# Graph convolution, graph attention and relational layers over pairs of graphs

A Trainium2 kernel in raw Bass, and a series of changes to it. Each change is traced through the code, then its result is given.

The kernel runs six passes over the pairs of graphs: two `digcn`, two `attention` and two `relational`, each taking its input from one DRAM buffer and writing the next; four of them also add a residual from a buffer that `RESIDUAL` names. Within a pass every engine walks the same steps, and in step s it works on pairs s, s - 1, s - 2 and so on, with two buffers, chosen by parity, for many of the tiles. PE transposes and multiplies into the eight PSUM banks, ACT and DVE split operands into a high and a low part and empty the banks, Pool does the small scale arithmetic, and SP and ACT issue the DMAs. Order between engines comes only from semaphores: `upto(p, t)` gives the count that a `Count` semaphore has once pair t of pass p is done, and `Loads` counts 16 per DMA on one semaphore per buffer. PSUM banks are reused within a step, so each rewrite needs a wait that covers every earlier reader.

## The inputs

The reference program's inputs, by name, type and shape:

~~~text
x: float32 [128, 64, 384]
adj: float32 [128, 64, 64]
L0_gnn_Wl: float32 [2, 384, 384]
L0_gnn_bl: float32 [2, 384]
L0_gnn_Ws: float32 [2, 384, 384]
L0_gnn_bs: float32 [2, 384]
L0_gnn_Wr: float32 [2, 384, 384]
L0_gnn_br: float32 [2, 384]
L0_gnn_ln_w: float32 [2, 384]
L0_gnn_ln_b: float32 [2, 384]
L1_gnn_Wq: float32 [384, 384]
L1_gnn_Wk: float32 [384, 384]
L1_gnn_Wv: float32 [384, 384]
L1_gnn_bv: float32 [384]
L1_gnn_Wo: float32 [384, 384]
L1_gnn_bo: float32 [384]
L2_gnn_Wq: float32 [384, 384]
L2_gnn_bq: float32 [384]
L2_gnn_Wk: float32 [384, 384]
L2_gnn_bk: float32 [384]
L2_gnn_Wv: float32 [384, 384]
L2_gnn_bv: float32 [384]
L2_gnn_beta: float32 []
L3_gnn_W_left: float32 [2, 384, 384]
L3_gnn_W_right: float32 [2, 384, 384]
L3_gnn_W_lin: float32 [2, 384, 384]
L3_gnn_b_lin: float32 [2, 384]
L3_gnn_ln_a: float32 [2, 384]
L3_gnn_ln_b: float32 [2, 384]
~~~

## The kernel

This version passes the check below. Parts that the changes do not touch are left out, as marked.

~~~python
import concourse.bass as bass
from concourse import mybir
from contextlib import ExitStack
import numpy as np
def four_graph_layers(nc, x, adj, adj_t, weights, vectors, beta, out):
    fp32 = mybir.dt.float32
    fp32r = mybir.dt.float32r
    ALU = mybir.AluOpType
    ACT = mybir.ActivationFunctionType
    AX = mybir.AxisListType
    GRAPHS, N, D = x.shape
    P = 2 * N
    PAIRS = GRAPHS // 2
    C = D // P
    HEADS, HD = 12, 32
    HPC = P // HD
    VS = HD + 2
    NEG = -1.0e30
    MASKED = -9.0e15
    TEMPER = float(D) ** 0.5
    SCALE = {2: float(D) ** -0.5, 3: float(HD) ** -0.5}
    DIGCN, ATTN, REL = (0, 1), (2, 3), (4, 5)
    ALL = DIGCN + ATTN + REL
    MATS = [(0, 3), (3, 3), (6, 4), (10, 3), (13, 3), (16, 3)]
    VECS = [(0, 5), (5, 5), (10, 2), (12, 3), (15, 3), (18, 3)]
    LAG = 4
# ... lines 27 to 30 left out
    with ctx:
        def sb(name, shape, dt=fp32):
            return ctx.enter_context(nc.sbuf_tensor(name, shape, dt))
        def dram(name):
            return nc.dram_tensor(name, (PAIRS, P, D), fp32, kind="Internal").ap()
        h0, x1, x2, x3, h3 = (dram(n) for n in ("h0", "x1", "x2", "x3", "h3"))
        SOURCE = [x_t, h0, x1, x2, x3, h3]
        RESIDUAL = [None, x_t, x1, x2, None, x3]
        TARGET = [h0, x1, x2, x3, h3, out_t]
# ... lines 40 to 106 left out
        bank = ctx.enter_context(nc.psum_tensor("bank", [P, 8, 512], fp32))
        MIX_BANK, Q_BANK, K_BANK, V_BANK, T_BANK = 3, 4, 5, 6, 7
        xt_ps = bank[:, T_BANK, 0:D]
        class Count:
            def __init__(self, name, passes):
                self.sem = ctx.enter_context(nc.semaphore(name))
                self.passes = passes
            def upto(self, p, t):
                return self.sem, t + (self.passes.index(p) * PAIRS + 1)
        class Loads:
            def __init__(self, name, passes, n=1):
                self.sems = [ctx.enter_context(nc.semaphore(f"{name}{b}")) for b in range(2)]
                self.passes, self.n = passes, n
            def upto(self, p, t, b):
                done = self.passes.index(p) * (PAIRS // 2)
                return self.sems[b], (t - b) * (8 * self.n) + 16 * self.n * (done + 1)
# ... lines 123 to 128 left out
        weights_in = [ctx.enter_context(nc.semaphore(f"weights_in{k}")) for k in range(2)]
        vectors_in = ctx.enter_context(nc.semaphore("vectors_in"))
        small_in = ctx.enter_context(nc.semaphore("small_in"))
        weights_hi = ctx.enter_context(nc.semaphore("weights_hi"))
        weights_lo = ctx.enter_context(nc.semaphore("weights_lo"))
        const_step = ctx.enter_context(nc.semaphore("const_step"))
        constants = ctx.enter_context(nc.semaphore("constants"))
        pass_done = ctx.enter_context(nc.semaphore("pass_done"))
        pool_waits = ctx.enter_context(nc.semaphore("pool_waits"))
        dve_waits = ctx.enter_context(nc.semaphore("dve_waits"))
        sp_waits = ctx.enter_context(nc.semaphore("sp_waits"))
# ... lines 140 to 142 left out
        GRAPH = DIGCN + REL
# ... lines 144 to 206 left out
        NORMED = (1, 2, 3, 5)
# ... lines 208 to 214 left out
        def past(t, n):
            return not isinstance(t, int) or t >= n
        def before_last(t):
            return not isinstance(t, int) or t + 1 < PAIRS
        def over_pairs(eng, body):
# ... lines 220 to 232 left out
        def _(sp):
# ... lines 234 to 246 left out
            for p in ALL:
                if p:
                    end_pass(sp, p - 1, 0)
                def body(s, b, live, p=p):
                    if isinstance(s, int) and p + 1 < len(ALL):
                        if 1 <= s <= MATS[p + 1][1]:
                            load_matrix(MATS[p + 1][0] + s - 1)
                        if s == 5:
                            load_vectors(p + 1)
                    if live(0):
                        if past(s, 2):
                            sp.wait_ge(*xt_ready.upto(p, s - 2)).then_inc(sp_waits, 1)
                        sp.dma_start(x_in[:, b], SOURCE[p][s]).then_inc(x_loaded.sems[b], 16)
                    t, o = s - 1, 1 - b
                    if live(1) and p in GRAPH:
                        if past(t, 2):
                            sp.wait_ge(*delta_ready.upto(p, t - 2)).then_inc(sp_waits, 1)
                            if p in REL:
                                sp.wait_ge(*umask_ready.upto(p, t - 2)).then_inc(sp_waits, 1)
                        for g in range(2):
                            half = slice(g * N, g * N + N)
                            sp.dma_start(edges[half, o, half], adj_c[t, half]
                                         ).then_inc(edges_loaded.sems[o], 16)
                            if p in REL:
                                sp.dma_start(edges_t[half, o, half], adj_t[t, half]
                                             ).then_inc(edges_t_loaded.sems[o], 16)
                    if live(1) and p in ATTN:
                        if past(t, 2):
                            sp.wait_ge(*addend_ready.upto(p, t - 2)).then_inc(sp_waits, 1)
                        sp.dma_start(edges_c[:, o], adj_c[t]).then_inc(edges_c_loaded.sems[o], 16)
                    if live(2) and p in NORMED:
                        t = s - 2
                        if past(t, 2):
                            if p == 2:
                                sp.wait_ge(*res_biased.upto(p, t - 2)).then_inc(sp_waits, 1)
                            else:
                                sp.wait_ge(*z_ready.upto(p, t - 2)).then_inc(sp_waits, 1)
                        sp.dma_start(res[:, b], RESIDUAL[p][t]).then_inc(res_loaded.sems[b], 16)
                over_pairs(sp, body)
            end_pass(sp, ALL[-1], 0)
        @block.tensor
        def _(pe):
            def three(outp, l_hi, l_lo, r_hi, r_lo):
                last = None
                for c in range(C):
                    for k, (l, r) in enumerate(((l_hi, r_hi), (l_hi, r_lo), (l_lo, r_hi))):
                        last = nc.tensor.matmul(outp, l(c), r(c), start=(c == 0 and k == 0),
                                                stop=(c == C - 1 and k == 2))
                return last
            def transpose_x(p, t, b):
                pe.wait_ge(*x_loaded.upto(p, t, b))
                if past(t, 1):
                    pe.wait_ge(*xt_lo_ready.upto(p, t - 1))
                for c in range(C):
                    last = nc.tensor.transpose(xt_ps[:, c * P:(c + 1) * P],
                                               x_in[:, b, c * P:(c + 1) * P], ident[:, :])
                last.then_inc(xt_ready.sem, 1)
            def token_major(outp, p, m, b, src_hi=xt_hi, src_lo=xt_lo):
                w = p % 2
                return three(outp, lambda c: src_hi[:, b, c], lambda c: src_lo[:, b, c],
                             lambda c: w_hi[:, w, m, c], lambda c: w_lo[:, w, m, c])
            def digcn(p):
                def body(s, b, live):
                    o = 1 - b
                    if live(1):
                        t = s - 1
                        pe.wait_ge(*xt_plain_ready.upto(p, t))
                        if past(t, 1):
                            pe.wait_ge(*logits_ready.upto(p, t - 1))
                        for c in range(C):
                            cols = plain[:, o, c * P:(c + 1) * P]
                            last = nc.tensor.matmul(bank[:, Q_BANK, 0:P], cols, cols,
                                                    start=(c == 0), stop=(c == C - 1))
                        last.then_inc(u_ready.sem, 1)
                        pe.wait_ge(*xt_lo_ready.upto(p, t))
                    if live(2):
                        context(p, s - 2, b)
                    for m in range(2):
                        if live(1):
                            value(p, s - 1, o, m)
                    if live(0):
                        transpose_x(p, s, b)
                    if live(1):
                        value(p, s - 1, o, 2)
                        transpose_delta(p, s - 1, o)
                over_pairs(pe, body)
            def value(p, t, b, m):
                if past(t, 1):
                    pe.wait_ge(*value_kept[m].upto(p, t - 1))
                token_major(bank[:, m, 0:D], p, m, b).then_inc(value_ready[m].sem, 1)
            def transpose_delta(p, t, b):
                pe.wait_ge(*delta_ready.upto(p, t))
                if past(t, 1):
                    pe.wait_ge(*delta_parts_ready.upto(p, t - 1))
                nc.tensor.transpose(bank[:, K_BANK, 0:P], delta[:, b], ident[:, :]
                                    ).then_inc(delta_t_ready.sem, 1)
            def context(p, t, b):
                pe.wait_ge(*delta_parts_ready.upto(p, t))
                parts = 3 if p in DIGCN else 1
                for m in range(parts):
                    pe.wait_ge(*value_kept[m].upto(p, t))
                if past(t, 1):
                    pe.wait_ge(*normed.upto(p, t - 1))
                for m in range(parts):
                    left = delta3[:, b, m] if p in DIGCN else delta_t[:, b]
                    last = nc.tensor.matmul(bank[:, V_BANK, 0:D], left, values[:, b, m * D:(m + 1) * D],
                                            start=(m == 0), stop=(m == parts - 1))
                last.then_inc(ctx_ready.sem, 1)
            def attention(p):
                def qkv(t, b):
                    pe.wait_ge(*xt_lo_ready.upto(p, t))
                    if past(t, 2):
                        pe.wait_ge(*heads_ready.upto(p, t - 2))
                    token_major(bank[:, Q_BANK, 0:D], p, 0, b).then_inc(q_ready.sem, 1)
                    token_major(bank[:, K_BANK, 0:D], p, 1, b).then_inc(k_ready.sem, 1)
                    if p == 2 and past(t, 3):
                        pe.wait_ge(*z_ready.upto(p, t - 3))
                    elif past(t, 1):
                        pe.wait_ge(*v_kept.upto(p, t - 1))
                    token_major(bank[:, V_BANK, 0:D], p, 2, b).then_inc(v_ready.sem, 1)
                def transpose_qk(t):
                    for bk, slot, kept, ready in ((Q_BANK, 0, q_kept, qt_ready), (K_BANK, 1, k_kept, kt_ready)):
                        pe.wait_ge(*kept.upto(p, t))
                        for c in range(C):
                            last = nc.tensor.transpose(bank[:, bk, c * P:(c + 1) * P],
                                                       plain[:, slot, c * P:(c + 1) * P], ident[:, :])
                        last.then_inc(ready.sem, 1)
                def transpose_probs(t):
                    pe.wait_ge(*probs_ready.upto(p, t))
                    for c in range(C):
                        for r in range(HPC):
                            last = nc.tensor.transpose(bank[:, c, r * P:(r + 1) * P], probs[:, c * HPC + r],
                                                       ident[:, :])
                        last.then_inc(probs_t_ready[c].sem, 1)
                def mix(t, b):
                    pe.wait_ge(*v_kept.upto(p, t))
                    for c in range(C):
                        pe.wait_ge(*probs_t_kept[c].upto(p, t))
                        if before_last(t) and c == 1:
                            pe.wait_ge(*q_lo_ready.upto(p, t + 1))
                        if before_last(t) and c == 2:
                            pe.wait_ge(*kb_lo_ready.upto(p, t + 1))
                        for r in range(HPC):
                            h = c * HPC + r
                            last = nc.tensor.matmul(bank[:, MIX_BANK + c, r * P:(r + 1) * P],
                                                    probs_t[:, b, h], v_aug[:, b, h * VS:h * VS + P],
                                                    start=True, stop=True)
                    last.then_inc(mixed_ready.sem, 1)
                def score(t):
                    pe.wait_ge(*q_lo_ready.upto(p, t))
                    pe.wait_ge(*kb_lo_ready.upto(p, t))
                    for c in range(C):
                        if past(t, 1):
                            pe.wait_ge(*probs_t_kept[c].upto(p, t - 1))
                        for k, (l, r) in enumerate(((q_hi, kb_hi), (q_hi, kb_lo), (q_lo, kb_hi))):
                            last = nc.tensor.matmul(bank[:, c, :], l[:, c], r[:, c].rearrange("p r j -> p (r j)"),
                                                    start=(k == 0), stop=(k == 2))
                    last.then_inc(scores_ready.sem, 1)
                def project(t, b):
                    pe.wait_ge(*ht_lo_ready.upto(p, t))
                    if before_last(t + 1):
                        pe.wait_ge(*v_kept.upto(p, t + 2))
                    token_major(bank[:, V_BANK, 0:D], p, 3, b, ht_hi, ht_lo).then_inc(proj_ready.sem, 1)
                def transpose_heads(t):
                    pe.wait_ge(*heads_ready.upto(p, t))
                    if before_last(t) and (before_last(t + 1)):
                        pe.wait_ge(*xt_lo_ready.upto(p, t + 2))
                    for c in range(C):
                        last = nc.tensor.transpose(xt_ps[:, c * P:(c + 1) * P], heads[:, c * P:(c + 1) * P],
                                                   ident[:, :])
                    last.then_inc(ht_ready.sem, 1)
                def body(s, b, live):
                    o = 1 - b
                    if live(1):
                        qkv(s - 1, o)
                        transpose_qk(s - 1)
                    if live(2):
                        transpose_probs(s - 2)
                        mix(s - 2, b)
                    if live(0):
                        if p == 2 and past(s, 3):
                            pe.wait_ge(*ht_lo_ready.upto(p, s - 3))
                        transpose_x(p, s, b)
                    if live(1):
                        score(s - 1)
                    if live(3) and p == 2:
                        project(s - 3, o)
                    if live(2) and p == 2:
                        transpose_heads(s - 2)
                over_pairs(pe, body)
            def relational(p):
                def body(s, b, live):
# ... lines 439 to 446 left out
                    if live(2):
# ... lines 448 to 451 left out
                        three(bank[:, Q_BANK, 0:2 * P],
                              lambda c: xt_hi[:, b, c], lambda c: xt_lo[:, b, c],
                              lambda c: m_hi[:, b, c], lambda c: m_lo[:, b, c]).then_inc(u_ready.sem, 1)
                    if live(1):
# ... lines 456 to 481 left out
                (digcn if p in DIGCN else attention if p in ATTN else relational)(p)
        @block.scalar
        def _(act):
            def take_hi(p, t, b):
                act.wait_ge(*xt_ready.upto(p, t))
                if past(t, 2):
                    if p in DIGCN:
                        act.wait_ge(*value_ready[2].upto(p, t - 2))
                    elif p in ATTN:
                        act.wait_ge(*v_ready.upto(p, t - 2))
                    else:
                        act.wait_ge(*u_ready.upto(p, t - 2))
                if p in DIGCN:
                    nc.scalar.activation(plain[:, b], xt_ps, ACT.Copy).then_inc(xt_plain_ready.sem, 1)
                nc.scalar.activation(xt_hi[:, b].rearrange("p c i -> p (c i)"), xt_ps, ACT.Copy
                                     ).then_inc(xt_hi_ready.sem, 1)
            def split_head(p, s):
                if isinstance(s, int) and p + 1 < len(ALL) and 1 <= s <= MATS[p + 1][1]:
                    take_weights(p + 1, s - 1)
            def take_weights(p, k):
                m = MATS[p][0] + k
                act.wait_ge(weights_in[m % 2], 16 * (m // 2 + 1))
                nc.scalar.activation(w_hi[:, p % 2, k], w_raw[:, m % 2], ACT.Copy).then_inc(weights_hi, 1)
            def store(p, t, b):
                act.wait_ge(*fin_ready.upto(p, t))
                act.dma_start(TARGET[p][t], fin[:, b]).then_inc(stored.sems[b], 16)
            def finish(p, t, b):
                if past(t, 2):
                    act.wait_ge(*stored.upto(p, t - 2, b))
                if p in NORMED:
                    act.wait_ge(*zln_shift.upto(p, t))
                    act.wait_ge(*z_mean.upto(p, t))
# ... lines 514 to 530 left out
            def normalise(p, t, b):
                act.wait_ge(*ln_shift.upto(p, t))
                act.wait_ge(*ctx_ready.upto(p, t))
                if past(t, 2):
                    act.wait_ge(*gained.upto(p, t - 2))
                nc.scalar.activation(y[:, b], bank[:, V_BANK, 0:D], ACT.Identity, bias=ln[:, b, 7:8],
                                     scale=ln[:, b, 6:7]).then_inc(normed.sem, 1)
            def digcn(p):
                def body(s, b, live):
                    o = 1 - b
                    if live(4):
                        store(p, s - 4, b)
                    if live(1):
                        exponentials(p, s - 1, o)
                    if live(3):
                        finish(p, s - 3, o)
                    if live(0):
                        take_hi(p, s, b)
                    if live(2):
                        normalise(p, s - 2, b)
                    split_head(p, s)
                over_pairs(act, body)
            def attention(p):
                def keep_qk(t):
                    for slot, (ready, kept, bk) in enumerate(((q_ready, q_kept, Q_BANK), (k_ready, k_kept, K_BANK))):
                        act.wait_ge(*ready.upto(p, t))
                        if past(t, 1):
                            act.wait_ge(*kt_ready.upto(p, t - 1))
                        nc.scalar.activation(plain[:, slot], bank[:, bk, 0:D], ACT.Copy).then_inc(kept.sem, 1)
                def exponentials_of_heads(t):
                    act.wait_ge(*shifted_ready.upto(p, t))
# ... lines 562 to 567 left out
                def take_qk(t):
                    act.wait_ge(*qt_ready.upto(p, t))
                    if past(t, 1):
                        act.wait_ge(*scores_ready.upto(p, t - 1))
                    nc.scalar.activation(q_hi.rearrange("p c i -> p (c i)"), bank[:, Q_BANK, 0:D], ACT.Copy
                                         ).then_inc(q_hi_ready.sem, 1)
                    act.wait_ge(*kt_ready.upto(p, t))
                    for r in range(HPC):
                        rows = slice(r * HD, (r + 1) * HD)
                        last = nc.scalar.activation(kb_hi[rows, :, r],
                                                    bank[rows, K_BANK, 0:D].rearrange("p (c j) -> p c j", c=C),
                                                    ACT.Copy)
                    last.then_inc(kb_hi_ready.sem, 1)
                def keep_probs_t(t, b):
                    for c in range(C):
# ... lines 583 to 585 left out
                        nc.scalar.activation(
                            probs_t[:, b, c * HPC:(c + 1) * HPC].rearrange("p h i -> p (h i)"),
                            bank[:, c, :], ACT.Copy).then_inc(probs_t_kept[c].sem, 1)
                def take_heads(t, b):
                    act.wait_ge(*ht_ready.upto(p, t))
                    if past(t, 2):
                        act.wait_ge(*proj_ready.upto(p, t - 2))
                    nc.scalar.activation(ht_hi[:, b].rearrange("p c i -> p (c i)"), xt_ps, ACT.Copy
                                         ).then_inc(ht_hi_ready.sem, 1)
                def body(s, b, live):
                    o = 1 - b
                    if live(4):
                        store(p, s - 4, b)
                    if live(1) and p == 2:
                        keep_qk(s - 1)
                    if live(2):
                        exponentials_of_heads(s - 2)
                    if live(1):
                        take_qk(s - 1)
                    if live(2):
                        keep_probs_t(s - 2, b)
                    if live(3) and p == 3:
                        finish(p, s - 3, o)
                    if live(0):
                        take_hi(p, s, b)
                    if live(3) and p == 2:
                        finish(p, s - 3, o)
                    if live(2) and p == 2:
                        take_heads(s - 2, b)
                    split_head(p, s)
                over_pairs(act, body)
            def relational(p):
                def body(s, b, live):
# ... lines 619 to 640 left out
                    if live(1):
# ... lines 642 to 645 left out
                        nc.scalar.activation(m_hi[:, o].rearrange("p c i -> p (c i)"),
                                             bank[:, 0:2, :].rearrange("p k i -> p (k i)")[:, 0:2 * D],
                                             ACT.Copy).then_inc(m_hi_ready.sem, 1)
                    if live(3):
                        finish(p, s - 3, o)
# ... lines 651 to 661 left out
        def _(dve):
            def take_lo(p, t, b):
                dve.wait_ge(*xt_hi_ready.upto(p, t))
                nc.vector.tensor_tensor(xt_lo[:, b].rearrange("p c i -> p (c i)"), xt_ps,
                                        xt_hi[:, b].rearrange("p c i -> p (c i)").bitcast(fp32),
                                        ALU.subtract).then_inc(xt_lo_ready.sem, 1)
            def take_weights(p, k):
                m = MATS[p][0] + k
                dve.wait_ge(weights_hi, m + 1)
                nc.vector.tensor_tensor(w_lo[:, p % 2, k], w_raw[:, m % 2], w_hi[:, p % 2, k].bitcast(fp32),
                                        ALU.subtract).then_inc(weights_lo, 1)
            def split_tail(p, s):
                if isinstance(s, int) and p + 1 < len(ALL) and 1 <= s <= MATS[p + 1][1]:
                    take_weights(p + 1, s - 1)
# ... lines 676 to 701 left out
            def z_moments(p, t, b):
                dve.wait_ge(*z_ready.upto(p, t))
                nc.vector.bn_stats(zstats[:, b], z[:, b]).then_inc(z_stats.sem, 1)
                dve.wait_ge(*z_stats.upto(p, t))
                if past(t, 2):
                    dve.wait_ge(*zln_shift.upto(p, t - 2)).then_inc(dve_waits, 1)
                nc.vector.bn_aggr(zmv[:, b], zstats[:, b]).then_inc(z_mean.sem, 1)
            def residual(p, t, b):
                dve.wait_ge(*offset.upto(p, t))
                dve.wait_ge(*res_loaded.upto(p, t, b))
                if past(t, 2):
                    dve.wait_ge(*fin_ready.upto(p, t - 2))
                nc.vector.scalar_tensor_tensor(out=z[:, b], in0=y_b[:, b], scalar=0.0, in1=res[:, b],
                                               op0=ALU.max, op1=ALU.add).then_inc(z_ready.sem, 1)
                z_moments(p, t, b)
            def keep_value(p, t, b, m, bk, bias):
# ... lines 718 to 723 left out
                def body(s, b, live):
                    o = 1 - b
                    if live(1):
                        t = s - 1
                        dve.wait_ge(*u_ready.upto(p, t))
                        if past(t, 2):
                            dve.wait_ge(*exp_ready.upto(p, t - 2)).then_inc(dve_waits, 1)
                        nc.vector.tensor_tensor_reduce(
                            out=logits[:, o], in0=bank[:, Q_BANK, 0:P], in1=other_graph[:, :],
                            scale=-1.0 / TEMPER, scalar=3.0e38, op0=ALU.add, op1=ALU.min,
                            accum_out=low[:, o]).then_inc(logits_ready.sem, 1)
                        mask_and_sum(p, t, o)
                    if live(2):
                        ctx_moments(p, s - 2, b)
                    for m in range(2):
                        if live(1):
                            keep_value(p, s - 1, o, m, m, m)
                    if live(0):
                        take_lo(p, s, b)
                    if live(1):
                        t = s - 1
                        keep_value(p, t, o, 2, 2, 2)
                        dve.wait_ge(*delta_t_ready.upto(p, t))
                        if past(t, 2):
                            dve.wait_ge(*ctx_ready.upto(p, t - 2))
                        nc.vector.tensor_tensor(delta3[:, o],
                                                bank[:, K_BANK, 0:P].unsqueeze(1).broadcast_to([P, 3, P]),
                                                split3[:, :, :], ALU.mult).then_inc(delta_parts_ready.sem, 1)
                    if live(2) and p in NORMED:
                        residual(p, s - 2, b)
                    split_tail(p, s)
                over_pairs(dve, body)
            def attention(p):
# ... lines 757 to 763 left out
                def keep_v(t, b):
# ... lines 765 to 767 left out
                    nc.vector.tensor_tensor(
                        v_aug[:, b, 0:HEADS * VS].rearrange("p (h d) -> p h d", h=HEADS)[:, :, 0:HD],
                        bank[:, V_BANK, 0:D].rearrange("p (h d) -> p h d", h=HEADS),
                        vec[:, p % 2, 0].rearrange("p (h d) -> p h d", h=HEADS), ALU.add
                    ).then_inc(v_kept.sem, 1)
                def largest(t, b):
                    dve.wait_ge(*scores_kept.upto(p, t))
# ... lines 775 to 781 left out
                def take_qk(t):
# ... lines 783 to 787 left out
                    for r in range(HPC):
                        rows = slice(r * HD, (r + 1) * HD)
                        last = nc.vector.tensor_tensor(kb_lo[rows, :, r],
                                                       bank[rows, K_BANK, 0:D].rearrange("p (c j) -> p c j", c=C),
                                                       kb_hi[rows, :, r].bitcast(fp32), ALU.subtract)
                    last.then_inc(kb_lo_ready.sem, 1)
                def divide(t, b):
                    mixed = bank[:, MIX_BANK:MIX_BANK + C, :].rearrange("p c (r x) -> p (c r) x", x=P)
# ... lines 796 to 807 left out
                    elif past(t, 1):
                        dve.wait_ge(*z_ready.upto(p, t - 1))
                    nc.vector.tensor_tensor(heads[:, :].rearrange("p (h d) -> p h d", h=HEADS),
                                            mixed[:, :, 0:HD],
                                            factor[:, b].unsqueeze(2).broadcast_to([P, HEADS, HD]),
                                            ALU.mult).then_inc(heads_ready.sem, 1)
                def keep_scores(t, b):
                    dve.wait_ge(*scores_ready.upto(p, t))
# ... lines 816 to 826 left out
                def body(s, b, live):
                    o = 1 - b
                    if live(2) and p == 2:
                        largest(s - 2, b)
                    if live(1):
                        if p == 3:
                            keep_qk(s - 1)
                        keep_v(s - 1, o)
                        take_qk(s - 1)
                    if live(3) and p == 3:
                        z_moments(p, s - 3, o)
                    if live(2):
                        divide(s - 2, b)
                    if live(0):
                        take_lo(p, s, b)
                    if live(1):
                        keep_scores(s - 1, o)
                    if live(3) and p == 2:
                        t = s - 3
                        dve.wait_ge(*proj_ready.upto(p, t))
                        dve.wait_ge(*res_biased.upto(p, t))
                        if past(t, 2):
                            dve.wait_ge(*fin_ready.upto(p, t - 2))
                        nc.vector.tensor_tensor(z[:, o], bank[:, V_BANK, 0:D], y[:, o], ALU.add
                                                ).then_inc(z_ready.sem, 1)
                        z_moments(p, t, o)
                    if live(2) and p == 2:
                        t = s - 2
                        dve.wait_ge(*ht_hi_ready.upto(p, t))
                        nc.vector.tensor_tensor(ht_lo[:, b].rearrange("p c i -> p (c i)"), xt_ps,
                                                ht_hi[:, b].rearrange("p c i -> p (c i)").bitcast(fp32),
                                                ALU.subtract).then_inc(ht_lo_ready.sem, 1)
                    split_tail(p, s)
                over_pairs(dve, body)
            def relational(p):
                def body(s, b, live):
                    o = 1 - b
                    if live(2):
                        t = s - 2
                        dve.wait_ge(*u_ready.upto(p, t))
                        dve.wait_ge(*umask_ready.upto(p, t))
                        if past(t, 2):
                            dve.wait_ge(*logits_ready.upto(p, t - 2))
                        nc.vector.tensor_tensor(masked_u[:, b],
                                                bank[:, Q_BANK, 0:2 * P].rearrange("p (m j) -> p m j", m=2),
                                                umask[:, b], ALU.mult).then_inc(masked_u_ready.sem, 1)
                        dve.wait_ge(*masked_u_ready.upto(p, t))
                        if past(t, 2):
                            dve.wait_ge(*exp_ready.upto(p, t - 2))
                        nc.vector.tensor_tensor(logits[:, b], masked_u[:, b, 0], masked_u[:, b, 1], ALU.add
                                                ).then_inc(logits_ready.sem, 1)
                        mask_and_sum(p, t, b)
                    if live(1):
                        keep_value(p, s - 1, o, 0, 2, 0)
                    if live(0):
                        take_lo(p, s, b)
                    if live(3) and p in NORMED:
                        residual(p, s - 3, o)
                    if live(1):
                        t = s - 1
                        dve.wait_ge(*m_hi_ready.upto(p, t))
                        nc.vector.tensor_tensor(m_lo[:, o].rearrange("p c i -> p (c i)"),
                                                bank[:, 0:2, :].rearrange("p k i -> p (k i)")[:, 0:2 * D],
                                                m_hi[:, o].rearrange("p c i -> p (c i)").bitcast(fp32),
                                                ALU.subtract).then_inc(m_lo_ready.sem, 1)
                    if live(2):
                        ctx_moments(p, s - 2, b)
                    split_tail(p, s)
                over_pairs(dve, body)
            for k in range(MATS[0][1]):
                take_weights(0, k)
            dve.wait_ge(constants, 1)
            for p in ALL:
                if p:
                    end_pass(dve, p - 1, 0)
                dve.wait_ge(vectors_in, 16 * (p + 1))
                (digcn if p in DIGCN else attention if p in ATTN else relational)(p)
        @block.gpsimd
        def _(pool):
# ... lines 906 to 934 left out
            nc.gpsimd.tensor_scalar(beta_scaled[:, :], beta_col[:, :], 1.0 / SCALE[3], None, ALU.mult
                                    ).then_inc(constants, 1)
            def z_scale(p, t, b):
                pool.wait_ge(*z_mean.upto(p, t))
                if past(t, 2):
                    pool.wait_ge(*fin_ready.upto(p, t - 2)).then_inc(pool_waits, 1)
                nc.gpsimd.tensor_scalar(zln[:, b, 0:1], zmv[:, b, 1:2], 1e-5, None, ALU.add
                                        ).then_inc(zln_step.sem, 1)
                pool.wait_ge(*zln_step.upto(p, t))
                nc.gpsimd.tensor_tensor(zln[:, b, 1:2], zln[:, b, 0:1], minus_half[:, :], ALU.pow
                                        ).then_inc(zln_scale.sem, 1)
                pool.wait_ge(*zln_scale.upto(p, t)).then_inc(pool_waits, 1)
                nc.gpsimd.tensor_scalar(zln[:, b, 2:3], zmv[:, b, 0:1], zln[:, b, 1:2], -1.0, ALU.mult, ALU.mult
                                        ).then_inc(zln_shift.sem, 1)
            def ctx_scale(p, t, b):
                pool.wait_ge(*ctx_mean.upto(p, t))
                pool.wait_ge(*rinv_ready.upto(p, t))
                if past(t, 2):
                    pool.wait_ge(*normed.upto(p, t - 2)).then_inc(pool_waits, 1)
                mean, var, r = mv[:, b, 0:1], mv[:, b, 1:2], rinv[:, b]
                at = [ln[:, b, k:k + 1] for k in range(8)]
                if p in DIGCN:
                    nc.gpsimd.tensor_scalar(at[0], var, r, r, ALU.mult, ALU.mult).then_inc(ln_step[0].sem, 1)
                    pool.wait_ge(*ln_step[0].upto(p, t)).then_inc(pool_waits, 1)
                    nc.gpsimd.tensor_scalar(at[1], at[0], 1e-12, None, ALU.add).then_inc(ln_step[1].sem, 1)
                    pool.wait_ge(*ln_step[1].upto(p, t))
                    nc.gpsimd.tensor_tensor(at[2], at[1], minus_half[:, :], ALU.pow).then_inc(ln_step[2].sem, 1)
                    pool.wait_ge(*ln_step[2].upto(p, t)).then_inc(pool_waits, 1)
                    inv = at[2]
                else:
                    nc.gpsimd.tensor_scalar(at[0], var, float(D) / (D - 1), None, ALU.mult
                                            ).then_inc(ln_step[0].sem, 1)
                    pool.wait_ge(*ln_step[0].upto(p, t))
                    nc.gpsimd.tensor_tensor(at[1], at[0], plus_half[:, :], ALU.pow).then_inc(ln_step[1].sem, 1)
                    pool.wait_ge(*ln_step[1].upto(p, t)).then_inc(pool_waits, 1)
                    nc.gpsimd.tensor_scalar(at[2], at[1], r, None, ALU.mult).then_inc(ln_step[2].sem, 1)
                    pool.wait_ge(*ln_step[2].upto(p, t)).then_inc(pool_waits, 1)
                    nc.gpsimd.tensor_scalar(at[3], at[2], 1e-3, None, ALU.add).then_inc(ln_extra[0].sem, 1)
                    pool.wait_ge(*ln_extra[0].upto(p, t))
                    nc.gpsimd.tensor_tensor(at[4], at[3], minus_one[:, :], ALU.pow).then_inc(ln_extra[1].sem, 1)
                    pool.wait_ge(*ln_extra[1].upto(p, t)).then_inc(pool_waits, 1)
                    inv = at[4]
                nc.gpsimd.tensor_scalar(at[6], inv, r, None, ALU.mult).then_inc(ln_scale.sem, 1)
                pool.wait_ge(*ln_scale.upto(p, t)).then_inc(pool_waits, 1)
                nc.gpsimd.tensor_scalar(at[7], mean, at[6], -1.0, ALU.mult, ALU.mult).then_inc(ln_shift.sem, 1)
            def gain_and_offset(p, t, b):
                g_row, b_row = VECS[p][1] - 2, VECS[p][1] - 1
                pool.wait_ge(*normed.upto(p, t))
                nc.gpsimd.tensor_tensor(y_g[:, b], y[:, b], vec[:, p % 2, g_row], ALU.mult
                                        ).then_inc(gained.sem, 1)
                pool.wait_ge(*gained.upto(p, t))
                if past(t, 2):
                    if p in NORMED:
                        pool.wait_ge(*z_ready.upto(p, t - 2))
                    else:
                        pool.wait_ge(*fin_ready.upto(p, t - 2))
                nc.gpsimd.tensor_tensor(y_b[:, b], y_g[:, b], vec[:, p % 2, b_row], ALU.add
                                        ).then_inc(offset.sem, 1)
            def digcn(p):
                def body(s, b, live):
                    if live(3) and p in NORMED:
                        z_scale(p, s - 3, 1 - b)
                    if live(2):
                        ctx_scale(p, s - 2, b)
                        gain_and_offset(p, s - 2, b)
                over_pairs(pool, body)
            def relational(p):
                def body(s, b, live):
                    o = 1 - b
                    if live(1):
                        t = s - 1
                        pool.wait_ge(*edges_loaded.upto(p, t, o))
                        pool.wait_ge(*edges_t_loaded.upto(p, t, o))
                        if past(t, 2):
                            pool.wait_ge(*masked_u_ready.upto(p, t - 2))
                        nc.gpsimd.tensor_tensor(umask[:, o, 0], edges[:, o], triangle[:, 0], ALU.mult
                                                ).then_inc(umask_low_ready.sem, 1)
                        pool.wait_ge(*umask_low_ready.upto(p, t))
                        nc.gpsimd.tensor_tensor(umask[:, o, 1], edges_t[:, o], triangle[:, 1], ALU.mult
                                                ).then_inc(umask_ready.sem, 1)
                    if live(3) and p in NORMED:
                        z_scale(p, s - 3, o)
                    if live(2):
                        ctx_scale(p, s - 2, b)
                        gain_and_offset(p, s - 2, b)
                over_pairs(pool, body)
            def attention(p):
                def body(s, b, live):
                    o = 1 - b
                    if live(1):
                        t = s - 1
                        pool.wait_ge(*edges_c_loaded.upto(p, t, o))
                        if past(t, 2):
                            pool.wait_ge(*scores_kept.upto(p, t - 2)).then_inc(pool_waits, 1)
                        if p == 2:
                            nc.gpsimd.tensor_scalar(addend[:, o], edges_c[:, o], 2.0 / SCALE[2], None, ALU.mult
                                                    ).then_inc(addend_ready.sem, 1)
# ... lines 1032 to 1043 left out
                    if live(2):
# ... lines 1045 to 1048 left out
                        nc.gpsimd.tensor_tensor(shifted[:, :, :], scores[:, :, :],
                                                top[:, b].unsqueeze(2).broadcast_to([P, HEADS, N]),
                                                ALU.subtract).then_inc(shifted_ready.sem, 1)
                    if live(3) and p == 2:
                        t = s - 3
                        pool.wait_ge(*res_loaded.upto(p, t, o))
                        if past(t, 2):
                            pool.wait_ge(*z_ready.upto(p, t - 2))
                        nc.gpsimd.tensor_tensor(y[:, o], res[:, o], vec[:, p % 2, 1], ALU.add
                                                ).then_inc(res_biased.sem, 1)
                    if live(3):
                        z_scale(p, s - 3, o)
                    if live(2) and p == 3:
                        t = s - 2
                        pool.wait_ge(*heads_ready.upto(p, t))
                        pool.wait_ge(*res_loaded.upto(p, t, b))
                        if past(t, 2):
                            pool.wait_ge(*fin_ready.upto(p, t - 2))
                        nc.gpsimd.tensor_tensor(z[:, b], heads[:, :], res[:, b], ALU.add
                                                ).then_inc(z_ready.sem, 1)
                over_pairs(pool, body)
            for p in ALL:
# ... lines 1071 to 1074 left out
def kernel(**inputs):
# ... lines 1076 to 1078 left out
    D, P = 384, 128
# ... lines 1080 to 1105 left out
    args = {n: nc.dram_tensor(f"in_{n}", v.shape, _mybir.dt.from_np(v.dtype), kind="ExternalInput").ap()
            for n, v in arrays.items()}
    out = nc.dram_tensor("out_0", a["x"].shape, _mybir.dt.from_np(a["x"].dtype), kind="ExternalOutput").ap()
# ... lines 1109 to 1113 left out
~~~

## The check

Each version is built for the chip and then run in the instruction-level simulator with its race detector on. The run must end, and the outputs must be finite and agree with the reference within bounds. A version can fail by a data race (a PSUM bank conflict among them), a semaphore race, a deadlock, NaN or inf, wrong values, a read of memory that it has not written, or a refusal by the build. The simulator fills memory that was never written with NaN and refuses most reads of bytes that still belong to an earlier tile.

## Change 1, to the kernel above

~~~diff
--- before.py
+++ after.py
@@ -319,13 +319,12 @@
                                                     start=(c == 0), stop=(c == C - 1))
                         last.then_inc(u_ready.sem, 1)
                         pe.wait_ge(*xt_lo_ready.upto(p, t))
-                    if live(2):
-                        context(p, s - 2, b)
-                    for m in range(2):
-                        if live(1):
-                            value(p, s - 1, o, m)
+                        value(p, t, o, 0)
+                        value(p, t, o, 1)
                     if live(0):
                         transpose_x(p, s, b)
+                    if live(2):
+                        context(p, s - 2, b)
                     if live(1):
                         value(p, s - 1, o, 2)
                         transpose_delta(p, s - 1, o)
@@ -358,11 +357,11 @@
                     if past(t, 2):
                         pe.wait_ge(*heads_ready.upto(p, t - 2))
                     token_major(bank[:, Q_BANK, 0:D], p, 0, b).then_inc(q_ready.sem, 1)
+                    if past(t, 1):
+                        pe.wait_ge(*kb_lo_ready.upto(p, t - 1))
                     token_major(bank[:, K_BANK, 0:D], p, 1, b).then_inc(k_ready.sem, 1)
                     if p == 2 and past(t, 3):
                         pe.wait_ge(*z_ready.upto(p, t - 3))
-                    elif past(t, 1):
-                        pe.wait_ge(*v_kept.upto(p, t - 1))
                     token_major(bank[:, V_BANK, 0:D], p, 2, b).then_inc(v_ready.sem, 1)
                 def transpose_qk(t):
                     for bk, slot, kept, ready in ((Q_BANK, 0, q_kept, qt_ready), (K_BANK, 1, k_kept, kt_ready)):
~~~

The change moves context behind transpose_x in the digcn order of PE, and in qkv adds a kb_lo_ready wait before the K product and drops the v_kept wait before the V product. Two things are to be checked: whether keep_v has read V_BANK for pair t - 1 before qkv rewrites it, and whether transpose_x and context in their new order wait only on work that can finish first.

DVE's attention body calls `keep_v(s - 1, o)` and then `take_qk(s - 1)`, whose last subtraction raises `kb_lo_ready`. VectorE's queue is strict FIFO, as the Trainium skill's PSUM page states, so `kb_lo_ready` for t - 1 follows the read of `V_BANK`. PE awaits that count in `score(t - 1)`, in step t, and again at the new line of `qkv(t)`, in step t + 1. The dropped wait is therefore implied, and the added one cannot block. Pass 2's other reader of bank 6, the `z` addition, stays covered by `z_ready` for t - 3.

In digcn step s `transpose_x` needs `x_loaded` for s, whose load waits on `xt_ready` for s - 2, and `xt_lo_ready` for s - 1, already awaited above it. `context(s - 2)` needs `delta_parts_ready` and `value_kept[m]` for s - 2, which DVE raises in step s - 1 from PE work of step s - 1, and `normed` for s - 3, which follows `context(s - 3)`. The two values now ahead of it need `value_kept[m]` for s - 2 only. Apart from `x_loaded`, whose load itself waits on an earlier step, each of these waits points to an earlier step, so the order closes no circle.

Verdict: it passes the check.

Result: the version passed the check.

## Change 2, to the kernel above

~~~diff
--- before.py
+++ after.py
@@ -355,12 +355,12 @@
             def attention(p):
                 def qkv(t, b):
                     pe.wait_ge(*xt_lo_ready.upto(p, t))
-                    if past(t, 2):
-                        pe.wait_ge(*heads_ready.upto(p, t - 2))
+                    if past(t, 1):
+                        pe.wait_ge(*heads_ready.upto(p, t - 1))
                     token_major(bank[:, Q_BANK, 0:D], p, 0, b).then_inc(q_ready.sem, 1)
                     token_major(bank[:, K_BANK, 0:D], p, 1, b).then_inc(k_ready.sem, 1)
-                    if p == 2 and past(t, 3):
-                        pe.wait_ge(*z_ready.upto(p, t - 3))
+                    if p == 2 and past(t, 2):
+                        pe.wait_ge(*z_ready.upto(p, t - 2))
                     elif past(t, 1):
                         pe.wait_ge(*v_kept.upto(p, t - 1))
                     token_major(bank[:, V_BANK, 0:D], p, 2, b).then_inc(v_ready.sem, 1)
@@ -404,8 +404,10 @@
                     last.then_inc(scores_ready.sem, 1)
                 def project(t, b):
                     pe.wait_ge(*ht_lo_ready.upto(p, t))
-                    if before_last(t + 1):
-                        pe.wait_ge(*v_kept.upto(p, t + 2))
+                    if before_last(t):
+                        pe.wait_ge(*v_kept.upto(p, t + 1))
+                        if before_last(t + 1):
+                            pe.wait_ge(*v_kept.upto(p, t + 2))
                     token_major(bank[:, V_BANK, 0:D], p, 3, b, ht_hi, ht_lo).then_inc(proj_ready.sem, 1)
                 def transpose_heads(t):
                     pe.wait_ge(*heads_ready.upto(p, t))
~~~

The change makes qkv wait on heads_ready and z_ready for one pair later than before, and adds a v_kept wait for pair t + 1 to project. Two things are to be checked: whether heads_ready for pair t - 1 can be reached without work that PE issues after qkv(t), and whether the same holds of z_ready for pair t - 2.

`qkv(t)` runs in PE step t + 1, and `mix(s - 2, b)`, which is `mix` for pair t - 1, stands behind it in that step. `heads_ready` rises once per pair, on the multiplication in `divide` that reads `mixed`, banks 3 to 5. The kernel passes the check, the comparison of its outputs with the reference included, so that read is held until `mix` of its pair has written the banks. In pass 2 `qkv(0)` skips the wait, since `past(0, 1)` is false. In step 2 `qkv(1)` awaits the first increment of `heads_ready`. It comes from `divide(0)`, `divide(0)` needs `mix(0)`, and `mix(0)` is queued on PE behind the wait; MATMULs start in program order. The semaphore stays one increment short and the circle is closed.

`z_ready` for t - 2 comes from the `z` addition, behind `dve.wait_ge(*proj_ready.upto(p, t))`. `project(s - 3, o)` for pair t - 2 also stands in step t + 1 behind `qkv(t)`: a second circle. `past(t, 2)` first holds at `qkv(2)` in step 3, which PE never reaches. The kernel deadlocks in step 2.

Verdict: it deadlocks.

Result: the version deadlocked.

~~~text
DeadlockException: Deadlock detected!
simulate(): machine quiescent with 47 timeline(s) still parked — deadlock:
  core 0 I-1632: parked on DeviceAcquire { device: Engine { engine: PE, component: WAIT_STAGE }, role: OTHER, parts: DeviceParts { mask: 65535, mode: 0 } }
  core 0 I-1632: parked on SemWait { wait: SyncWait { sync_type: semaphore, id: 197, ant_name: Some("heads_ready"), wait_mode: sem_ge_imm, wait_value: Some(1), wait_reg: None }, receive_overhead_ns: 29 }
  core 0 I-1633: parked on DeviceAcquire { device: Engine { engine: PE, component: WAIT_STAGE }, role: OTHER, parts: DeviceParts { mask: 65535, mode: 0 } }
  core 0 I-1634: parked on DeviceAcquire { device: Engine { engine: PE, component: WAIT_STAGE }, role: OTHER, parts: DeviceParts { mask: 65535, mode: 0 } }
[cut]
~~~

## Change 3, to the kernel above

~~~diff
--- before.py
+++ after.py
@@ -889,6 +889,8 @@
                                                 bank[:, 0:2, :].rearrange("p k i -> p (k i)")[:, 0:2 * D],
                                                 m_hi[:, o].rearrange("p c i -> p (c i)").bitcast(fp32),
                                                 ALU.subtract).then_inc(m_lo_ready.sem, 1)
+                    if live(3) and p in NORMED:
+                        residual(p, s - 3, o)
                     if live(2):
                         ctx_moments(p, s - 2, b)
                     split_tail(p, s)
@@ -1001,6 +1003,8 @@
             def relational(p):
                 def body(s, b, live):
                     o = 1 - b
+                    if live(3):
+                        ctx_scale(p, s - 3, o)
                     if live(1):
                         t = s - 1
                         pool.wait_ge(*edges_loaded.upto(p, t, o))
@@ -1012,11 +1016,10 @@
                         pool.wait_ge(*umask_low_ready.upto(p, t))
                         nc.gpsimd.tensor_tensor(umask[:, o, 1], edges_t[:, o], triangle[:, 1], ALU.mult
                                                 ).then_inc(umask_ready.sem, 1)
-                    if live(3) and p in NORMED:
-                        z_scale(p, s - 3, o)
-                    if live(2):
-                        ctx_scale(p, s - 2, b)
-                        gain_and_offset(p, s - 2, b)
+                    if live(3):
+                        gain_and_offset(p, s - 3, o)
+                        if p in NORMED:
+                            z_scale(p, s - 3, o)
                 over_pairs(pool, body)
             def attention(p):
                 def body(s, b, live):
~~~

The change adds a residual call after the m_lo subtraction in the relational body of DVE, and moves ctx_scale and gain_and_offset on Pool from pair s - 2 to s - 3. Two things are to be checked: whether the Pool order leaves ACT and DVE no circular wait through ln_shift and offset, and whether z_ready rises once per pair, as upto counts.

For one pair the printed waits run from `ctx_moments` in DVE step s - 1 to `ctx_scale` in Pool step s, then `normalise` on `ln_shift`, `gain_and_offset` on `normed`, and `residual` in DVE step s on `offset`. Each link awaits the one ahead of it and none a later one, so these waits form no circle.

DVE's relational body keeps `residual(p, s - 3, o)` after `take_lo`, and the diff adds the same call after the `m_lo` subtraction. In pass 5, which is in `NORMED`, `z_ready` thus rises twice per pair, while `upto` counts one. SP loads `res` for pair 2 into buffer 0 once `z_ready` reaches pair 0's count. The first `residual` of pair 0 supplies it. The second `residual` of pair 0 still has to read `res[:, 0]`, and its `res_loaded` wait is pair 0's count, 16 below that of the new load. The DMA write and this read race.

The second `z_moments` also passes its `z_stats` wait on the first call's increment, but DVE issues it after the racing read.

Verdict: it fails with a data race.

Result: the version failed with a data race.

~~~text
RaceCondition: Single-core race (core 0)
READ(res) without proper synchronization with prior op WRITE(res) that updates res_loaded0 to 1568, but this READ only waited on res_loaded0 >= 1552. The prior op is SDMA packets on HWDGE queue of SP (qSPDynamicHW) engines 0,1,2,3,4,5,6,7,8,9,10,11,12,13,14,15 (#1201 on engine 0).
Prior Instruction I-602 :  SP DMACopy out=[dt.float32@res_set:[[768, 128], [1, 384]]] in=[dt.float32@x3_set+98304:[[384, 128], [1, 384]]] queue=qSPDynamicHW mode=Copy oob_is_err=True cce_op=AluOpType.bypass single_packet=False ant_dge_precooked=True  update:S[res_loaded0]+=16
[cut]
~~~
